# A change to a kernel

A Trainium2 kernel in Tile. Each change is traced through the code before it is run; then its result is given, and at the end why.

## The inputs

From the reference program:

~~~python
kernel_name = 'mk_adj_resnorm_d4_adj_256_c5a1b3'
~~~

The reference program's inputs, by name, type and shape:

~~~text
x: float32 [3327, 256]
adj: float32 [3327, 3327]
L0_gnn_W: float32 [256, 512]
L1_gnn_gcn_w: float32 [256, 256]
L1_gnn_gcn_b: float32 [256]
L1_gnn_ln_g: float32 [256]
L1_gnn_ln_b: float32 [256]
L1_gnn_w_in: float32 [256, 1024]
L1_gnn_conv_w: float32 [512, 4]
L1_gnn_conv_b: float32 [512]
L1_gnn_w_xp: float32 [512, 48]
L1_gnn_w_dt: float32 [16, 512]
L1_gnn_b_dt: float32 [512]
L1_gnn_A_log: float32 [512, 16]
L1_gnn_D_skip: float32 [512]
L1_gnn_w_out: float32 [512, 256]
L2_gnn_W: float32 [256, 256]
L2_gnn_attn_src: float32 [1, 256]
L2_gnn_attn_dst: float32 [1, 256]
L3_gnn_W1: float32 [64, 256]
L3_gnn_W2: float32 [64, 64]
L3_gnn_W3: float32 [64, 256]
L3_gnn_U1: float32 [2, 256, 256]
L3_gnn_U2: float32 [2, 256, 256]
L3_gnn_ln_g: float32 [256]
L3_gnn_ln_b: float32 [256]
~~~

## The kernel

This version passes the check below. Parts that the changes do not touch are left out, as marked.

~~~python
import math
from contextlib import ExitStack
import concourse.bass as bass
import concourse.tile as tile
from concourse import mybir
from concourse.masks import make_identity
from concourse._compat import with_exitstack
F32 = mybir.dt.float32
BF16 = mybir.dt.bfloat16
I32 = mybir.dt.int32
AF = mybir.ActivationFunctionType
ALU = mybir.AluOpType
AX = mybir.AxisListType
PSUM = bass.MemoryType.PSUM
P = 128
D = 256
EPS = 1e-5
JH = 13
JC = 9
JS = 6
WC = 384
DI = 512
NG = DI // P
DS = 16
DTR = 16
DA = 64
TOP_P = 0.9
NEG = -1e30
LN15 = math.log(1.5)
SEG = 104
RP0, RPT = 6, 7
TIES = 16
UNDER = 24.0
KC = 416
@with_exitstack
def gnn_kernel(ctx: ExitStack, tc: tile.TileContext, n: int, a: dict, out: bass.AP):
    nc = tc.nc
    nt = -(-n // P)
    npad = nt * P
    consts = ctx.enter_context(tc.tile_pool(name="consts", bufs=1))
    keep = ctx.enter_context(tc.tile_pool(name="keep", bufs=1))
    small = ctx.enter_context(tc.tile_pool(name="small", bufs=4))
    ident = consts.tile([P, P], F32, name="ident")
    make_identity(nc, ident)
    eps_t = consts.tile([P, 1], F32, name="eps_t")
    nc.vector.memset(eps_t, EPS)
    rdeg = consts.tile([P, nt], F32, name="rdeg")
    X = keep.tile([P, nt, D], F32, name="X")
    def load(pool, name):
        t = pool.tile(list(a[name].shape), F32, name=name)
        nc.sync.dma_start(t, a[name])
        return t
    def load_row(pool, name):
        src = a[name]
        t = pool.tile([P, D], F32, name=name)
        nc.sync.dma_start(t, bass.AP(tensor=src.tensor, offset=src.offset, ap=[[0, P], [1, D]]))
        return t
    def rstd_of(dst, var):
        std = small.tile([P, var.shape[1]], F32, name="std")
        nc.scalar.activation(std, var, AF.Sqrt, bias=eps_t)
        nc.vector.reciprocal(dst, std)
    def stats(mv, y):
        st = small.tile([P, 6], F32, name="bnst")
        nc.vector.bn_stats(st, y)
        nc.vector.bn_aggr(mv, st)
    def standardize(dst, y, mean, rstd):
        nc.vector.tensor_scalar(dst, y, mean, rstd, op0=ALU.subtract, op1=ALU.mult)
    def layernorm(dst, y):
        mv = small.tile([P, 2], F32, name="mv")
        stats(mv, y)
        rs = small.tile([P, 1], F32, name="rs")
        rstd_of(rs, mv[:, 1:2])
        standardize(dst, y, mv[:, 0:1], rs)
    def transposed(pool, psum, src, name):
        pt = psum.tile([P, D // P, P], F32, name="ps")
        for k in range(D // P):
            nc.tensor.transpose(pt[:, k, :], src[:, k * P:(k + 1) * P], ident)
        t = pool.tile([P, D // P, P], F32, name=name)
        nc.scalar.copy(t, pt)
        return t
    def aggregate(atp, psum, it, rhs, cols, jh=JH):
        acc = psum.tile([P, cols], F32, name="acc")
        for j0 in range(0, nt, jh):
            m = min(jh, nt - j0)
            at = atp.tile([P, jh, P], F32, name="at")
            nc.sync.dma_start(at[:, :m, :], a["adjT"][it][:, j0:j0 + m, :])
            for j in range(m):
                nc.tensor.matmul(acc, at[:, j, :], rhs[:, j0 + j, :],
                                 start=(j0 + j == 0), stop=(j0 + j == nt - 1))
        return acc
    def attend(pool, psum, w, rhs):
        acc = psum.tile([P, D], F32, name="acc")
        for j0 in range(0, nt, 4):
            m = min(4, nt - j0)
            pt = psum.tile([P, 4, P], F32, name="ps")
            for j in range(m):
                nc.tensor.transpose(pt[:, j, :], w[:, (j0 + j) * P:(j0 + j + 1) * P], ident)
            wt = pool.tile([P, 4, P], F32, name="wt", bufs=3)
            nc.scalar.copy(wt[:, :m, :], pt[:, :m, :])
            for j in range(m):
                nc.tensor.matmul(acc, wt[:, j, :], rhs[:, j0 + j, :],
                                 start=(j0 + j == 0), stop=(j0 + j == nt - 1))
        return acc
    with tc.tile_pool(name="l01", bufs=1) as xpool:
        X0 = xpool.tile([P, nt, D], F32, name="X0")
        with tc.tile_pool(name="l0", bufs=1) as pool, tc.tile_pool(name="l0w", bufs=2) as work, \
                tc.tile_pool(name="l0at", bufs=4) as atp, \
                tc.tile_pool(name="l0p", bufs=2, space=PSUM) as psum:
            xa = pool.tile([P, nt, D + 1], F32, name="xa")
# ... lines 110 to 112 left out
            for it in range(nt):
                xt = work.tile([P, D // P, P], F32, name="xt")
                nc.sync.dma_start(xt, a["xT"][:, :, it * P:(it + 1) * P])
                acc = aggregate(atp, psum, it, xa, D + 1)
                deg = small.tile([P, 1], F32, name="deg")
                nc.vector.tensor_scalar_add(deg, acc[:, D:D + 1], 1.0)
                nc.vector.reciprocal(rdeg[:, it:it + 1], deg)
                m = work.tile([P, D], F32, name="m")
                nc.vector.tensor_scalar_mul(m, acc[:, :D], rdeg[:, it:it + 1])
                mt = transposed(work, psum, m, "mt")
                po = psum.tile([P, D], F32, name="po")
                for k in range(4):
                    nc.tensor.matmul(po, xt[:, k, :] if k < 2 else mt[:, k - 2, :], w0[:, k, :],
                                     start=(k == 0), stop=(k == 3))
                y = work.tile([P, D], F32, name="y")
                nc.vector.tensor_add(y, po, xa[:, it, :D])
                layernorm(X0[:, it, :], y)
        with tc.tile_pool(name="l1b", bufs=1) as wpool, tc.tile_pool(name="l1aw", bufs=2) as cwork, \
                tc.tile_pool(name="l1at", bufs=3) as atp, tc.tile_pool(name="l1c", bufs=2) as ch, \
                tc.tile_pool(name="l1t", bufs=4) as tmp, tc.tile_pool(name="l1s", bufs=3) as work, \
                tc.tile_pool(name="l1p", bufs=2, space=PSUM) as psum, \
                tc.tile_pool(name="l1q", bufs=1, space=PSUM) as cpsum, \
                tc.tile_pool(name="l1y", bufs=1, space=PSUM) as ypsum:
            gw = load(wpool, "gcn_w")
            gb = wpool.tile([1, D], F32, name="gcn_b")
            nc.sync.dma_start(gb, bass.AP(tensor=a["gcn_b"].tensor, offset=a["gcn_b"].offset, ap=[[0, 1], [1, D]]))
            one = wpool.tile([1, P], F32, name="one")
            nc.vector.memset(one, 1.0)
            def by_channel(name):
                t = wpool.tile([P, D // P], F32, name=name)
                nc.sync.dma_start(t, bass.AP(tensor=a[name].tensor, offset=a[name].offset, ap=[[1, P], [P, D // P]]))
                return t
            g1, b1 = by_channel("ln1_g"), by_channel("ln1_b")
            w_in, conv_w, conv_b, w_xp, w_dt, b_dt, d_skip, w_out, A = (
                load(wpool, x) for x in
                ("w_in", "conv_w", "conv_b", "w_xp", "w_dt", "b_dt", "D_skip", "w_out", "A_log"))
            nc.scalar.activation(A, A, AF.Exp)
            nc.vector.tensor_scalar_mul(A, A, -1.0)
            carry = wpool.tile([P, DS, NG], F32, name="carry")
            nc.vector.memset(carry, 0.0)
            last = wpool.tile([P, NG, 3], F32, name="last")
            nc.vector.memset(last, 0.0)
            R = DTR + 2 * DS
            nch = -(-npad // WC)
            hTs = {}
            def scratch(name):
                return tmp.tile([P, NG, 3 + WC], F32, name="t")
            def convolve():
                for it in range(nt):
                    c, i = divmod(it * P, WC)
                    if i == 0:
                        hTs[c] = ch.tile([P, D // P, WC], F32, name="hT")
                    acc = cpsum.tile([P, D], F32, name="acc")
                    for j in range(nt):
                        if j % JC == 0:
                            m = min(JC, nt - j)
                            at = atp.tile([P, JC, P], F32, name="at")
                            nc.sync.dma_start(at[:, :m, :], a["adjT"][it][:, j:j + m, :])
                        nc.tensor.matmul(acc, at[:, j % JC, :], X0[:, j, :], start=(j == 0), stop=(j == nt - 1))
                        if j % JS == JS - 1:
                            yield it
                    m = cwork.tile([P, D], F32, name="m")
                    nc.scalar.copy(m, acc)
                    mt = transposed(cwork, cpsum, m, "mt")
                    po = cpsum.tile([P, D], F32, name="acc")
                    for k in range(2):
                        nc.tensor.matmul(po, mt[:, k, :], gw[:, k, :], start=(k == 0), stop=False)
                    nc.tensor.matmul(po, one, gb, start=False, stop=True)
                    h = cwork.tile([P, D], F32, name="h")
                    nc.scalar.activation(h, po, AF.Relu)
                    mv = small.tile([P, 2], F32, name="mv")
                    stats(mv, h)
                    rs = small.tile([P, 1], F32, name="rs")
                    rstd_of(rs, mv[:, 1:2])
                    standardize(h, h, mv[:, 0:1], rs)
                    pt = cpsum.tile([P, D // P, P], F32, name="ps")
                    for k in range(2):
                        nc.tensor.transpose(pt[:, k, :], h[:, k * P:(k + 1) * P], ident)
                        nc.scalar.activation(hTs[c][:, k, i:i + P], pt[:, k, :], AF.Identity,
                                             scale=g1[:, k:k + 1], bias=b1[:, k:k + 1])
                    yield it + 1
            stream = convolve()
            done = 0
            def pump(steps=1, tiles=0):
                nonlocal done
                while steps > 0 or done < min(tiles, nt):
                    t = next(stream, None)
                    if t is None:
                        return
                    done, steps = t, steps - 1
            def project(c, g, w):
                ps = psum.tile([P, WC], F32, name="ps")
                for k in range(2):
                    nc.tensor.matmul(ps[:, :w], w_in[:, k, g * P:(g + 1) * P], hTs[c][:, k, :w],
                                     start=(k == 0), stop=(k == 1))
                return ps[:, :w]
            def head(c):
                w = min(WC, npad - c * WC)
                xc = scratch("xc")
                nc.vector.tensor_copy(xc[:, :, :3], last)
                u = ch.tile([P, NG, WC], F32, name="u")[:, :, :w]
                for g in range(NG):
                    nc.scalar.copy(xc[:, g, 3:3 + w], project(c, g, w))
                    ug = u[:, g, :]
                    nc.vector.tensor_scalar(ug, xc[:, g, 0:w], conv_w[:, g, 0:1], conv_b[:, g:g + 1],
                                            op0=ALU.mult, op1=ALU.add)
                    for k in range(1, 4):
                        nc.vector.scalar_tensor_tensor(ug, xc[:, g, k:k + w], conv_w[:, g, k:k + 1], ug,
                                                       op0=ALU.mult, op1=ALU.add)
                nc.vector.tensor_copy(last, xc[:, :, w:w + 3])
                nc.scalar.activation(u, u, AF.Silu)
                ps = psum.tile([P, WC], F32, name="ps")
                for g in range(NG):
                    nc.tensor.matmul(ps[:R, :w], w_xp[:, g, :], u[:, g, :],
                                     start=(g == 0), stop=(g == NG - 1))
                dbc = ch.tile([R, WC], F32, name="dbc")
                nc.scalar.copy(dbc[:, :w], ps[:R, :w])
                dt = ch.tile([P, NG, WC], F32, name="dt")[:, :, :w]
                e, e1 = scratch("e")[:, :, :w], scratch("e1")[:, :, :w]
                for g in range(NG):
                    ps = psum.tile([P, WC], F32, name="ps")
                    nc.tensor.matmul(ps[:, :w], w_dt[:, g * P:(g + 1) * P], dbc[:DTR, :w],
                                     start=True, stop=True)
                    nc.scalar.activation(dt[:, g, :], ps[:, :w], AF.Identity, bias=b_dt[:, g:g + 1])
                    nc.scalar.activation(e[:, g, :], ps[:, :w], AF.Abs, bias=b_dt[:, g:g + 1])
                nc.scalar.activation(e, e, AF.Exp, scale=-1.0)
                nc.vector.tensor_scalar_add(e1, e, 1.0)
                nc.vector.scalar_tensor_tensor(e, e1, 1.0, e, op0=ALU.subtract, op1=ALU.subtract)
                nc.scalar.activation(e1, e1, AF.Ln)
                nc.vector.tensor_sub(e1, e1, e)
                nc.vector.scalar_tensor_tensor(dt, dt, 0.0, e1, op0=ALU.max, op1=ALU.add)
                du = ch.tile([P, NG, WC], F32, name="du")[:, :, :w]
                nc.vector.tensor_mul(du, dt, u)
                return u, dbc, dt, du
            def scan(dbc, dt, du, s, ys):
                w = dt.shape[2]
                bc = []
                for r in (DTR + s, DTR + DS + s):
                    ps = psum.tile([P, WC], F32, name="ps")
                    nc.tensor.matmul(ps[:, :w], ident[:R, r:r + 1].to_broadcast([R, P]), dbc[:, :w],
                                     start=True, stop=True)
                    row = work.tile([P, 1, WC], F32, name="row", bufs=4)
                    nc.scalar.copy(row[:, 0, :w], ps[:, :w])
                    bc.append(row[:, :, :w].to_broadcast([P, NG, w]))
                dA = work.tile([P, NG, WC], F32, name="dA", bufs=2)[:, :, :w]
                for g in range(NG):
                    nc.scalar.activation(dA[:, g, :], dt[:, g, :], AF.Exp, scale=A[:, g, s:s + 1])
                h = work.tile([P, NG, WC], F32, name="h")[:, :, :w]
                nc.vector.tensor_mul(h, du, bc[0])
                for g in range(NG):
                    nc.vector.tensor_tensor_scan(h[:, g, :], dA[:, g, :], h[:, g, :], initial=carry[:, s, g:g + 1],
                                                 op0=ALU.mult, op1=ALU.add)
                nc.vector.tensor_copy(carry[:, s, :], h[:, :, w - 1])
                nc.vector.tensor_mul(h, h, bc[1])
                for g in range(NG):
                    nc.tensor.matmul(ys[g][:, :w], ident, h[:, g, :], start=(s == 0), stop=(s == DS - 1))
            def tail(c, u, ys):
                w = u.shape[2]
                sz, y = scratch("sz")[:, :, :w], scratch("y")[:, :, :w]
                for g in range(NG):
                    nc.scalar.activation(sz[:, g, :], project(c, NG + g, w), AF.Silu)
                for g in range(NG):
                    nc.vector.scalar_tensor_tensor(y[:, g, :], u[:, g, :], d_skip[:, g:g + 1], ys[g][:, :w],
                                                   op0=ALU.mult, op1=ALU.add)
                nc.vector.tensor_mul(y, y, sz)
                nt_c = w // P
                xo = cwork.tile([P, WC // P, D], F32, name="xo")
                mv = small.tile([P, WC // P, 2], F32, name="mvc")
                for i in range(nt_c):
                    po = psum.tile([P, WC], F32, name="ps")[:, :D]
                    for g in range(NG):
                        nc.tensor.matmul(po, y[:, g, i * P:(i + 1) * P], w_out[:, g, :],
                                         start=(g == 0), stop=(g == NG - 1))
                    nc.vector.tensor_add(xo[:, i, :], X0[:, c * WC // P + i, :], po)
                    stats(mv[:, i, :], xo[:, i, :])
                rs = small.tile([P, WC // P], F32, name="rsc")
                rstd_of(rs[:, :nt_c], mv[:, :nt_c, 1])
                for i in range(nt_c):
                    nc.gpsimd.tensor_scalar(X[:, c * WC // P + i, :], xo[:, i, :], mv[:, i, 0:1], rs[:, i:i + 1],
                                            op0=ALU.subtract, op1=ALU.mult)
            tw = WC // P
            pump(tiles=tw + 1)
            nxt = head(0)
            for c in range(nch):
                u, dbc, dt, du = nxt
                ys = [ypsum.tile([P, WC], F32, name=f"y{g}") for g in range(NG)]
                for s in range(DS):
                    scan(dbc, dt, du, s, ys)
                    pump()
                    if s == 9 and c + 1 < nch:
                        pump(tiles=(c + 2) * tw)
                        nxt = head(c + 1)
                tail(c, u, ys)
    with tc.tile_pool(name="l2", bufs=1) as pool, tc.tile_pool(name="l2w", bufs=2) as work, \
            tc.tile_pool(name="l2p", bufs=3, space=PSUM) as psum:
        wg = load(pool, "gat_w")
        asr, ads = (load_row(pool, x) for x in ("attn_src", "attn_dst"))
        H = pool.tile([P, nt, D], F32, name="H")
        col = pool.tile([P, nt, 2], F32, name="col")
        src = pool.tile([P, npad], F32, name="src")
        mv_all = pool.tile([P, nt, 2], F32, name="mv_all")
        rs_all = pool.tile([P, nt], F32, name="rs_all")
        for it in range(nt):
            xt = transposed(work, psum, X[:, it, :], "xt")
            po = psum.tile([P, D], F32, name="acc")
            for k in range(2):
                nc.tensor.matmul(po, xt[:, k, :], wg[:, k, :], start=(k == 0), stop=(k == 1))
            nc.scalar.copy(H[:, it, :], po)
            for k, v in enumerate((asr, ads)):
                scr = work.tile([P, D], F32, name="scr")
                nc.vector.scalar_tensor_tensor(scr, H[:, it, :], 1.0, v, op0=ALU.mult, op1=ALU.mult,
                                               accum_out=col[:, it, k:k + 1])
        for j0 in range(0, nt, 4):
            m = min(4, nt - j0)
            pt = psum.tile([P, 4, P], F32, name="ps")
            for j in range(m):
                nc.tensor.transpose(pt[:, j, :], col[:, j0 + j, 0:1].to_broadcast([P, P]), ident)
            nc.scalar.copy(src[:, j0 * P:(j0 + m) * P], pt[:, :m, :].rearrange("p a b -> p (a b)"))
        for it in range(nt):
            ad = work.tile([P, n], F32, name="ad")
            nc.sync.dma_start(ad, a["adj"][it * P:(it + 1) * P, :])
            s = work.tile([P, npad], F32, name="s", bufs=3)
            if npad > n:
                nc.vector.memset(s[:, n:], 0.0)
            sn = s[:, :n]
            nc.scalar.activation(sn, src[:, :n], AF.Identity, bias=col[:, it, 1:2])
            nc.vector.scalar_tensor_tensor(sn, sn, 0.2, sn, op0=ALU.mult, op1=ALU.max)
            nc.vector.scalar_tensor_tensor(sn, ad, 0.0, sn, op0=ALU.is_gt, op1=ALU.mult)
            neg = small.tile([P, 1], F32, name="neg")
            nc.vector.reduce_max(neg, sn, axis=AX.X)
            nc.vector.tensor_scalar_mul(neg, neg, -1.0)
            nc.scalar.activation(sn, sn, AF.Exp, bias=neg)
            den = small.tile([P, 1], F32, name="den")
            nc.vector.scalar_tensor_tensor(sn, ad, 0.0, sn, op0=ALU.is_gt, op1=ALU.mult, accum_out=den)
            nc.vector.tensor_scalar_add(den, den, 1e-8)
            nc.vector.reciprocal(den, den)
            acc = attend(work, psum, s, H)
            o = work.tile([P, D], F32, name="o")
            nc.vector.tensor_scalar_mul(o, acc, den)
            ex = work.tile([P, D], F32, name="ex")
            nc.vector.tensor_scalar_min(ex, o, 0.0)
            nc.scalar.activation(ex, ex, AF.Exp)
            nc.vector.scalar_tensor_tensor(o, o, 0.0, X[:, it, :], op0=ALU.max, op1=ALU.add)
            nc.vector.scalar_tensor_tensor(X[:, it, :], ex, -1.0, o, op0=ALU.add, op1=ALU.add)
            stats(mv_all[:, it, :], X[:, it, :])
        rstd_of(rs_all, mv_all[:, :, 1])
        for it in range(nt):
            standardize(X[:, it, :], X[:, it, :], mv_all[:, it, 0:1], rs_all[:, it:it + 1])
    with tc.tile_pool(name="l3", bufs=1) as pool, tc.tile_pool(name="l3s", bufs=4) as sm:
        w1, u1, u2 = (load(pool, x) for x in ("W1", "U1", "U2"))
        w2 = pool.tile([DA, 2 * DA], F32, name="w2")
        w3 = pool.tile([P, 2, 2 * DA], F32, name="w3")
# ... lines 365 to 369 left out
        pw = pool.tile([P, 23], F32, name="pw")
        for k in range(23):
            nc.vector.memset(pw[:, k:k + 1], 2.0 ** -(k + 1))
        ones = pool.tile([P, 8 * RPT], F32, name="ones")
        nc.vector.memset(ones, 1.0)
        count = pool.tile([P, TIES], F32, name="count")
        for k in range(TIES):
            nc.vector.memset(count[:, k:k + 1], k)
        valid = pool.tile([P, 1], F32, name="valid")
        if npad > n:
            nc.vector.reduce_sum(valid, ident[:, P - (npad - n):], axis=AX.X)
            nc.vector.tensor_scalar(valid, valid, -1.0, 1.0, op0=ALU.mult, op1=ALU.add)
        else:
            nc.vector.memset(valid, 1.0)
        Xa = pool.tile([P, nt, D], F32, name="Xa")
        Xf = pool.tile([P, nt, D], F32, name="Xf")
        nseg = npad // SEG
        def keys(work, psum, xs):
            kT = pool.tile([2 * DA, half], F32, name="kT")
            for it in range(nt):
                xt = transposed(work, psum, xs[:, it, :], "xt")
                pk = psum.tile([2 * DA, P], F32, name="ps")
                for k in range(2):
                    nc.tensor.matmul(pk, w3[:, k, :], xt[:, k, :], start=(k == 0), stop=(k == 1))
                a, j = (0, it) if it * P < half else (DA, it - half // P)
                nc.scalar.copy(kT[a:a + DA, j * P:(j + 1) * P], pk[a:a + DA, :])
            return kT
        def query(work, psum, xs, it):
            xt = transposed(work, psum, xs[:, it, :], "xt")
            p1 = psum.tile([DA, P], F32, name="ps")
            for k in range(2):
                nc.tensor.matmul(p1, w1[:, k, :], xt[:, k, :], start=(k == 0), stop=(k == 1))
            q1 = work.tile([DA, P], F32, name="q1")
            nc.scalar.copy(q1, p1)
            p2 = psum.tile([2 * DA, P], F32, name="ps")
            nc.tensor.matmul(p2, w2, q1, start=True, stop=True)
            q = work.tile([2 * DA, P], F32, name="q")
            nc.scalar.copy(q, p2)
            return q
        def logits(work, psum, xs, kT, it, bufs):
            q = query(work, psum, xs, it)
            e = work.tile([P, npad], F32, name="e", bufs=bufs)
            if npad > n:
                nc.gpsimd.memset(e[:, n:], NEG)
            for c0 in range(0, half, KC):
                for a in (0, DA):
                    c = c0 + (half if a else 0)
                    w = min(KC, n - c)
                    pl = psum.tile([P, 512], F32, name="ps")
                    nc.tensor.matmul(pl[:, :w], q[a:a + DA, :], kT[a:a + DA, c0:c0 + w], start=True, stop=True)
                    nc.scalar.copy(e[:, c:c + w], pl[:, :w])
            return e
        def segment_tops(work, z):
            cand = work.tile([P, nseg * 8], F32, name="cand")
            for s in range(nseg):
                nc.vector.max(cand[:, s * 8:(s + 1) * 8], z[:, s * SEG:(s + 1) * SEG])
            return cand
        def ranked(work, cand, rounds):
            top = work.tile([P, 8 * RPT], F32, name="top")
            for r in range(rounds):
                nc.vector.max(top[:, r * 8:(r + 1) * 8], cand)
                if r + 1 < rounds:
                    nc.vector.match_replace(cand, top[:, r * 8:(r + 1) * 8], cand, NEG)
            return top
        def exponentials(e, mx, total):
            neg = sm.tile([P, 1], F32, name="neg")
            nc.vector.tensor_scalar(neg, mx, -1.0, LN15, op0=ALU.mult, op1=ALU.add)
            nc.scalar.activation(e, e, AF.Exp, bias=neg, accum_out=total)
            return neg
        def crossing(work, v, top, k, base, lim):
            cs = work.tile([P, 8 * RPT], F32, name="cs")
            nc.vector.tensor_tensor_scan(cs[:, :k], ones[:, :k], top[:, :k], initial=base, op0=ALU.mult, op1=ALU.add)
            vs = work.tile([P, 8 * RPT], F32, name="vs")
            nc.vector.scalar_tensor_tensor(vs[:, :k], cs[:, :k], lim, top[:, :k], op0=ALU.is_ge, op1=ALU.mult)
            nc.vector.reduce_max(v, vs[:, :k], axis=AX.X)
            return cs
        def limit(total):
            lim = sm.tile([P, 1], F32, name="lim")
            nc.vector.tensor_scalar_mul(lim, total, TOP_P)
            return lim
        def search_short(work, e, total, v, kept):
            top = ranked(work, segment_tops(work, e), RP0)
            k = 8 * RP0
            neg = exponentials(e, top[:, 0:1], total)
            nc.scalar.activation(top[:, :k], top[:, :k], AF.Exp, bias=neg)
            crossing(work, v, top, k, 0.0, limit(total))
            nc.vector.scalar_tensor_tensor(e, e, v, e, op0=ALU.is_ge, op1=ALU.mult, accum_out=kept)
        def search_long(work, e, total, v, kept):
            m8 = sm.tile([P, 8], F32, name="m8")
            nc.vector.max(m8, e)
            hneg = sm.tile([P, 1], F32, name="hneg")
            nc.vector.tensor_scalar(hneg, m8[:, 0:1], -0.5, LN15 / 2, op0=ALU.mult, op1=ALU.add)
            junk = work.tile([P, npad], BF16, name="ajunk", bufs=1)
            root = sm.tile([P, 1], F32, name="root")
            nc.scalar.activation(junk, e, AF.Exp, bias=hneg, scale=0.5, accum_out=root)
            exponentials(e, m8[:, 0:1], total)
            lim = limit(total)
            def t1(name):
                return sm.tile([P, 1], F32, name=name)
# ... lines 469 to 472 left out
            z = work.tile([P, npad], F32, name="z", bufs=1)
            djunk = work.tile([P, npad], BF16, name="djunk", bufs=1)
            def over(c, m):
                nc.vector.scalar_tensor_tensor(djunk, e, c, e, op0=ALU.is_ge, op1=ALU.mult, accum_out=m)
            m1, m2, sg = t1("m1"), t1("m2"), t1("sg")
            nc.scalar.activation(junk, e, AF.Sign, bias=c1, scale=-1.0, accum_out=sg)
            over(c1, m1)
            rc = t1("rc")
            nc.vector.reciprocal(rc, c1)
            na, k1 = t1("na"), t1("k1")
            nc.vector.tensor_scalar(na, m1, lim, rc, op0=ALU.subtract, op1=ALU.mult)
            nc.vector.tensor_scalar(k1, sg, -0.5, npad / 2, op0=ALU.mult, op1=ALU.add)
            den, nu, p, q = t1("den"), t1("nu"), t1("p"), t1("q")
            nc.vector.tensor_scalar(den, k1, 0.5, UNDER, op0=ALU.mult, op1=ALU.add)
# ... lines 487 to 517 left out
            r, rep = t1("r"), sm.tile([P, TIES], F32, name="rep")
# ... lines 519 to 526 left out
        def normalizer(kept, total):
            rt = sm.tile([P, 1], F32, name="rt")
            nc.vector.reciprocal(rt, total)
            f = sm.tile([P, 1], F32, name="f")
            nc.vector.tensor_scalar(f, kept, rt, 1e-12, op0=ALU.mult, op1=ALU.max)
            nc.vector.reciprocal(f, f)
            nc.vector.tensor_mul(f, f, rt)
            return f
        def attention(work, psum, dst, xs, e, total, kept):
            f = normalizer(kept, total)
            acc = attend(work, psum, e, xs)
            nc.scalar.mul(dst, acc, f)
        def top_p(work, e, total):
            lim = limit(total)
            junk = work.tile([P, n], BF16, name="junk", bufs=1)
            c = sm.tile([P, 1], F32, name="c")
            nc.vector.memset(c, 2.0 ** -7)
            d = sm.tile([P, 1], F32, name="d")
            mass = sm.tile([P, 1], F32, name="mass")
            def over():
                nc.vector.scalar_tensor_tensor(junk, e, c, e, op0=ALU.is_ge, op1=ALU.mult, accum_out=mass)
# ... lines 548 to 552 left out
            bits = sm.tile([P, 23], F32, name="bits")
# ... lines 554 to 560 left out
            ties = sm.tile([P, 1], F32, name="ties")
# ... lines 562 to 565 left out
            r = work.tile([P, n], F32, name="rank", bufs=1)
# ... lines 567 to 569 left out
            kept = sm.tile([P, 1], F32, name="kept")
            nc.vector.scalar_tensor_tensor(e, e, 1.0, r, op0=ALU.mult, op1=ALU.mult, accum_out=kept)
            return kept
        def attention_any(work, psum, dst, xs, kT, it):
            e = logits(work, psum, xs, kT, it, 1)
            m8 = sm.tile([P, 8], F32, name="m8")
            nc.vector.max(m8, e)
            total = sm.tile([P, 1], F32, name="total")
            exponentials(e, m8[:, 0:1], total)
            kept = top_p(work, e[:, :n], total)
            f = normalizer(kept, total)
            acc = attend(work, psum, e, xs)
            nc.scalar.mul(dst, acc, f)
        def diffuse(work, atp, psum, dst, xs, it):
            acc = aggregate(atp, psum, it, xs, D, 9)
            t = work.tile([P, D], F32, name="t")
            nc.vector.tensor_add(t, acc, xs[:, it, :])
            nc.vector.tensor_scalar_mul(dst, t, rdeg[:, it:it + 1])
        def finish(work, psum, it, xf2, xa2):
            pz = psum.tile([P, D], F32, name="acc")
# ... lines 590 to 593 left out
            h = work.tile([P, D], F32, name="h")
# ... lines 595 to 602 left out
        def unresolved(psum, tot_all, v_all, kept_all):
            tol = 4e-6
            a = sm.tile([P, nt], F32, name="fa", bufs=1)
            f1 = sm.tile([P, nt], F32, name="f1", bufs=1)
            f2 = sm.tile([P, nt], F32, name="f2", bufs=1)
# ... lines 608 to 614 left out
            pf = psum.tile([1, nt], F32, name="ps")
            nc.tensor.matmul(pf, ones[:, 0:1], f1, start=True, stop=True)
            fl = pool.tile([1, nt + 1], I32, name="fl")
            nc.vector.tensor_copy(fl[:, :nt], pf)
            s = sm.tile([1, 1], F32, name="fs", bufs=1)
# ... lines 620 to 622 left out
        def sums(name):
            return pool.tile([P, nt], F32, name=name)
        def one_pass(xs, search, step):
            tot_all, v_all, kept_all = sums("tot_all"), sums("v_all"), sums("kept_all")
            with tc.tile_pool(name="l3w", bufs=2) as work, tc.tile_pool(name="l3at", bufs=3) as atp, \
                    tc.tile_pool(name="l3p", bufs=3, space=PSUM) as psum:
                kT = keys(work, psum, xs)
                def ahead(it):
                    e = logits(work, psum, xs, kT, it, 3)
                    search(work, e, tot_all[:, it:it + 1], v_all[:, it:it + 1], kept_all[:, it:it + 1])
                    return e
# ... lines 634 to 641 left out
            with tc.If(bad > 0):
                for it in range(nt):
                    b = nc.values_load(fl[0:1, it:it + 1])
                    with tc.If(b > 0):
                        with tc.tile_pool(name="l3w", bufs=2) as work, tc.tile_pool(name="l3at", bufs=2) as atp, \
                                tc.tile_pool(name="l3p", bufs=3, space=PSUM) as psum:
                            step(it, work, psum, atp, lambda dst: attention_any(work, psum, dst, xs, kT, it), again=True)
        def first(it, work, psum, atp, attend_to, again=False):
            attend_to(Xa[:, it, :])
            if not again:
                diffuse(work, atp, psum, Xf[:, it, :], X, it)
        def second(it, work, psum, atp, attend_to, again=False):
            xa2 = work.tile([P, D], F32, name="xa2")
            attend_to(xa2)
            xf2 = work.tile([P, D], F32, name="xf2")
            diffuse(work, atp, psum, xf2, Xf, it)
            finish(work, psum, it, xf2, xa2)
        one_pass(X, search_short, first)
        one_pass(Xa, search_long, second)
def kernel(**inputs):
# ... lines 662 to 666 left out
    nt = -(-n // P)
    npad = nt * P
    def rows(w):
        return w.reshape(w.shape[0] // P, P, *w.shape[1:]).swapaxes(0, 1)
    x = np.pad(i["x"], ((0, npad - n), (0, 0)))
# ... lines 672 to 705 left out
    aps = {
        k: nc.dram_tensor(f"in_{k}", v.shape, mybir.dt.from_np(v.dtype), kind="ExternalInput").ap()
        for k, v in arrays.items()
    }
    out = nc.dram_tensor("out", (n, D), F32, kind="ExternalOutput").ap()
# ... lines 711 to 715 left out
~~~

## The check

Each version is built for the chip and then run in the instruction-level simulator with its race detector on. The run must end, and the outputs must be finite and agree with the reference within bounds. A version can fail by a data race, a semaphore race, a deadlock, NaN or inf, wrong values, a read of memory that it has not written, or a refusal by the build. The simulator fills memory that was never written with NaN and refuses most reads of bytes that still belong to an earlier tile. Tile gives a tile its slot at its first write; tiles of one tag take their slots in the order in which the code first writes them, while other ready work may be reordered; a deadlock over slots is found when the kernel is built.

## Change 1, to the kernel above

~~~diff
--- before.py
+++ after.py
@@ -17,8 +17,7 @@
 EPS = 1e-5
 JH = 13
 JC = 9
-JS = 6
-WC = 384
+WC = 512
 DI = 512
 NG = DI // P
 DS = 16
@@ -127,10 +126,10 @@
                 y = work.tile([P, D], F32, name="y")
                 nc.vector.tensor_add(y, po, xa[:, it, :D])
                 layernorm(X0[:, it, :], y)
-        with tc.tile_pool(name="l1b", bufs=1) as wpool, tc.tile_pool(name="l1aw", bufs=2) as cwork, \
-                tc.tile_pool(name="l1at", bufs=3) as atp, tc.tile_pool(name="l1c", bufs=2) as ch, \
-                tc.tile_pool(name="l1t", bufs=4) as tmp, tc.tile_pool(name="l1s", bufs=3) as work, \
-                tc.tile_pool(name="l1p", bufs=2, space=PSUM) as psum, \
+        with tc.tile_pool(name="l1b", bufs=1) as wpool, tc.tile_pool(name="l1aw", bufs=1) as cwork, \
+                tc.tile_pool(name="l1at", bufs=2) as atp, tc.tile_pool(name="l1c", bufs=2) as ch, \
+                tc.tile_pool(name="l1t", bufs=3) as tmp, tc.tile_pool(name="l1s", bufs=2) as work, \
+                tc.tile_pool(name="l1p", bufs=3, space=PSUM) as psum, \
                 tc.tile_pool(name="l1q", bufs=1, space=PSUM) as cpsum, \
                 tc.tile_pool(name="l1y", bufs=1, space=PSUM) as ypsum:
             gw = load(wpool, "gcn_w")
@@ -154,43 +153,55 @@
             nc.vector.memset(last, 0.0)
             R = DTR + 2 * DS
             nch = -(-npad // WC)
-            hTs = {}
-            def scratch(name):
+            tw = WC // P
+            hTs, us, szs = {}, {}, {}
+            def scratch():
                 return tmp.tile([P, NG, 3 + WC], F32, name="t")
             def convolve():
+                rest = None
                 for it in range(nt):
-                    c, i = divmod(it * P, WC)
-                    if i == 0:
-                        hTs[c] = ch.tile([P, D // P, WC], F32, name="hT")
-                    acc = cpsum.tile([P, D], F32, name="acc")
+                    cb = cpsum.tile([P, 2, D], F32, name="cb")
+                    acc, tp = cb[:, 0, :], cb[:, 1, :]
                     for j in range(nt):
                         if j % JC == 0:
                             m = min(JC, nt - j)
                             at = atp.tile([P, JC, P], F32, name="at")
                             nc.sync.dma_start(at[:, :m, :], a["adjT"][it][:, j:j + m, :])
                         nc.tensor.matmul(acc, at[:, j % JC, :], X0[:, j, :], start=(j == 0), stop=(j == nt - 1))
-                        if j % JS == JS - 1:
+                        if j % JC == JC - 1:
+                            if rest is not None:
+                                rest()
+                                rest = None
                             yield it
                     m = cwork.tile([P, D], F32, name="m")
                     nc.scalar.copy(m, acc)
-                    mt = transposed(cwork, cpsum, m, "mt")
-                    po = cpsum.tile([P, D], F32, name="acc")
+                    yield it
                     for k in range(2):
-                        nc.tensor.matmul(po, mt[:, k, :], gw[:, k, :], start=(k == 0), stop=False)
-                    nc.tensor.matmul(po, one, gb, start=False, stop=True)
+                        nc.tensor.transpose(tp[:, k * P:(k + 1) * P], m[:, k * P:(k + 1) * P], ident)
+                    mt = cwork.tile([P, D], F32, name="mt")
+                    nc.scalar.copy(mt, tp)
+                    for k in range(2):
+                        nc.tensor.matmul(acc, mt[:, k * P:(k + 1) * P], gw[:, k, :], start=(k == 0), stop=False)
+                    nc.tensor.matmul(acc, one, gb, start=False, stop=True)
                     h = cwork.tile([P, D], F32, name="h")
-                    nc.scalar.activation(h, po, AF.Relu)
+                    nc.scalar.activation(h, acc, AF.Relu)
                     mv = small.tile([P, 2], F32, name="mv")
                     stats(mv, h)
                     rs = small.tile([P, 1], F32, name="rs")
                     rstd_of(rs, mv[:, 1:2])
                     standardize(h, h, mv[:, 0:1], rs)
-                    pt = cpsum.tile([P, D // P, P], F32, name="ps")
-                    for k in range(2):
-                        nc.tensor.transpose(pt[:, k, :], h[:, k * P:(k + 1) * P], ident)
-                        nc.scalar.activation(hTs[c][:, k, i:i + P], pt[:, k, :], AF.Identity,
-                                             scale=g1[:, k:k + 1], bias=b1[:, k:k + 1])
-                    yield it + 1
+                    def rest(it=it, h=h):
+                        c, i = divmod(it * P, WC)
+                        if i == 0:
+                            hTs[c] = ch.tile([P, D // P, WC], F32, name="hT")
+                        pt = psum.tile([P, WC], F32, name="ps")
+                        for k in range(2):
+                            nc.tensor.transpose(pt[:, k * P:(k + 1) * P], h[:, k * P:(k + 1) * P], ident)
+                            nc.scalar.activation(hTs[c][:, k, i:i + P], pt[:, k * P:(k + 1) * P], AF.Identity,
+                                                 scale=g1[:, k:k + 1], bias=b1[:, k:k + 1])
+                    yield it
+                rest()
+                yield nt
             stream = convolve()
             done = 0
             def pump(steps=1, tiles=0):
@@ -208,9 +219,9 @@
                 return ps[:, :w]
             def head(c):
                 w = min(WC, npad - c * WC)
-                xc = scratch("xc")
+                xc = scratch()
                 nc.vector.tensor_copy(xc[:, :, :3], last)
-                u = ch.tile([P, NG, WC], F32, name="u")[:, :, :w]
+                u = us[c] = ch.tile([P, NG, WC], F32, name="u")[:, :, :w]
                 for g in range(NG):
                     nc.scalar.copy(xc[:, g, 3:3 + w], project(c, g, w))
                     ug = u[:, g, :]
@@ -219,90 +230,125 @@
                     for k in range(1, 4):
                         nc.vector.scalar_tensor_tensor(ug, xc[:, g, k:k + w], conv_w[:, g, k:k + 1], ug,
                                                        op0=ALU.mult, op1=ALU.add)
+                    yield None
                 nc.vector.tensor_copy(last, xc[:, :, w:w + 3])
                 nc.scalar.activation(u, u, AF.Silu)
+                sz = szs[c] = scratch()[:, :, :w]
+                for g in range(NG):
+                    nc.scalar.activation(sz[:, g, :], project(c, NG + g, w), AF.Silu)
+                yield None
                 ps = psum.tile([P, WC], F32, name="ps")
                 for g in range(NG):
                     nc.tensor.matmul(ps[:R, :w], w_xp[:, g, :], u[:, g, :],
                                      start=(g == 0), stop=(g == NG - 1))
                 dbc = ch.tile([R, WC], F32, name="dbc")
                 nc.scalar.copy(dbc[:, :w], ps[:R, :w])
-                dt = ch.tile([P, NG, WC], F32, name="dt")[:, :, :w]
-                e, e1 = scratch("e")[:, :, :w], scratch("e1")[:, :, :w]
+                yield None
+                e, e1 = scratch()[:, :, :w], scratch()[:, :, :w]
+                v = ch.tile([P, NG, WC], F32, name="v", bufs=1)[:, :, :w]
                 for g in range(NG):
                     ps = psum.tile([P, WC], F32, name="ps")
                     nc.tensor.matmul(ps[:, :w], w_dt[:, g * P:(g + 1) * P], dbc[:DTR, :w],
                                      start=True, stop=True)
-                    nc.scalar.activation(dt[:, g, :], ps[:, :w], AF.Identity, bias=b_dt[:, g:g + 1])
+                    nc.scalar.activation(v[:, g, :], ps[:, :w], AF.Identity, bias=b_dt[:, g:g + 1])
                     nc.scalar.activation(e[:, g, :], ps[:, :w], AF.Abs, bias=b_dt[:, g:g + 1])
+                yield None
                 nc.scalar.activation(e, e, AF.Exp, scale=-1.0)
                 nc.vector.tensor_scalar_add(e1, e, 1.0)
                 nc.vector.scalar_tensor_tensor(e, e1, 1.0, e, op0=ALU.subtract, op1=ALU.subtract)
                 nc.scalar.activation(e1, e1, AF.Ln)
+                yield None
                 nc.vector.tensor_sub(e1, e1, e)
-                nc.vector.scalar_tensor_tensor(dt, dt, 0.0, e1, op0=ALU.max, op1=ALU.add)
-                du = ch.tile([P, NG, WC], F32, name="du")[:, :, :w]
-                nc.vector.tensor_mul(du, dt, u)
-                return u, dbc, dt, du
-            def scan(dbc, dt, du, s, ys):
+                dt = ch.tile([P, NG, WC], F32, name="dt", bufs=1)[:, :, :w]
+                nc.vector.scalar_tensor_tensor(dt, v, 0.0, e1, op0=ALU.max, op1=ALU.add)
+                nc.vector.tensor_mul(v, dt, u)
+                yield dbc, dt, v
+            def rows(x, s):
+                dbc, dt, du = x
                 w = dt.shape[2]
                 bc = []
                 for r in (DTR + s, DTR + DS + s):
                     ps = psum.tile([P, WC], F32, name="ps")
                     nc.tensor.matmul(ps[:, :w], ident[:R, r:r + 1].to_broadcast([R, P]), dbc[:, :w],
                                      start=True, stop=True)
-                    row = work.tile([P, 1, WC], F32, name="row", bufs=4)
+                    row = work.tile([P, 1, WC], F32, name="row", bufs=3)
                     nc.scalar.copy(row[:, 0, :w], ps[:, :w])
                     bc.append(row[:, :, :w].to_broadcast([P, NG, w]))
-                dA = work.tile([P, NG, WC], F32, name="dA", bufs=2)[:, :, :w]
+                dA = work.tile([P, NG, WC], F32, name="dA")[:, :, :w]
                 for g in range(NG):
                     nc.scalar.activation(dA[:, g, :], dt[:, g, :], AF.Exp, scale=A[:, g, s:s + 1])
+                return bc, dA
+            def scan(x, s, bc, dA):
+                du = x[2]
+                w = du.shape[2]
+                db = work.tile([P, NG, WC], F32, name="db", bufs=1)[:, :, :w]
+                nc.vector.tensor_mul(db, du, bc[0])
                 h = work.tile([P, NG, WC], F32, name="h")[:, :, :w]
-                nc.vector.tensor_mul(h, du, bc[0])
                 for g in range(NG):
-                    nc.vector.tensor_tensor_scan(h[:, g, :], dA[:, g, :], h[:, g, :], initial=carry[:, s, g:g + 1],
+                    nc.vector.tensor_tensor_scan(h[:, g, :], dA[:, g, :], db[:, g, :], initial=carry[:, s, g:g + 1],
                                                  op0=ALU.mult, op1=ALU.add)
                 nc.vector.tensor_copy(carry[:, s, :], h[:, :, w - 1])
                 nc.vector.tensor_mul(h, h, bc[1])
+                return h
+            def gate(c, ys):
+                u = us[c]
+                w = u.shape[2]
                 for g in range(NG):
-                    nc.tensor.matmul(ys[g][:, :w], ident, h[:, g, :], start=(s == 0), stop=(s == DS - 1))
-            def tail(c, u, ys):
-                w = u.shape[2]
-                sz, y = scratch("sz")[:, :, :w], scratch("y")[:, :, :w]
-                for g in range(NG):
-                    nc.scalar.activation(sz[:, g, :], project(c, NG + g, w), AF.Silu)
-                for g in range(NG):
-                    nc.vector.scalar_tensor_tensor(y[:, g, :], u[:, g, :], d_skip[:, g:g + 1], ys[g][:, :w],
+                    nc.vector.scalar_tensor_tensor(u[:, g, :], u[:, g, :], d_skip[:, g:g + 1], ys[g][:, :w],
                                                    op0=ALU.mult, op1=ALU.add)
-                nc.vector.tensor_mul(y, y, sz)
-                nt_c = w // P
-                xo = cwork.tile([P, WC // P, D], F32, name="xo")
-                mv = small.tile([P, WC // P, 2], F32, name="mvc")
-                for i in range(nt_c):
+                nc.vector.tensor_mul(u, u, szs[c])
+            def back(c):
+                u = us[c]
+                m = u.shape[2] // P
+                mv = small.tile([P, tw, 2], F32, name="mvc")
+                for i in range(m):
+                    it = c * tw + i
                     po = psum.tile([P, WC], F32, name="ps")[:, :D]
                     for g in range(NG):
-                        nc.tensor.matmul(po, y[:, g, i * P:(i + 1) * P], w_out[:, g, :],
+                        nc.tensor.matmul(po, u[:, g, i * P:(i + 1) * P], w_out[:, g, :],
                                          start=(g == 0), stop=(g == NG - 1))
-                    nc.vector.tensor_add(xo[:, i, :], X0[:, c * WC // P + i, :], po)
-                    stats(mv[:, i, :], xo[:, i, :])
-                rs = small.tile([P, WC // P], F32, name="rsc")
-                rstd_of(rs[:, :nt_c], mv[:, :nt_c, 1])
-                for i in range(nt_c):
-                    nc.gpsimd.tensor_scalar(X[:, c * WC // P + i, :], xo[:, i, :], mv[:, i, 0:1], rs[:, i:i + 1],
+                    nc.vector.tensor_add(X[:, it, :], X0[:, it, :], po)
+                    stats(mv[:, i, :], X[:, it, :])
+                rs = small.tile([P, tw], F32, name="rsc")
+                rstd_of(rs[:, :m], mv[:, :m, 1])
+                for i in range(m):
+                    it = c * tw + i
+                    nc.gpsimd.tensor_scalar(X[:, it, :], X[:, it, :], mv[:, i, 0:1], rs[:, i:i + 1],
                                             op0=ALU.subtract, op1=ALU.mult)
-            tw = WC // P
-            pump(tiles=tw + 1)
-            nxt = head(0)
+            pump(tiles=tw)
+            x = None
+            for x in head(0):
+                pump()
+            pump(tiles=tw + 2)
+            nxt = rows(x, 0)
+            ys = None
             for c in range(nch):
-                u, dbc, dt, du = nxt
-                ys = [ypsum.tile([P, WC], F32, name=f"y{g}") for g in range(NG)]
+                w = us[c].shape[2]
+                ahead = None
                 for s in range(DS):
-                    scan(dbc, dt, du, s, ys)
+                    cur = nxt
+                    if s + 1 < DS:
+                        nxt = rows(x, s + 1)
+                    h = scan(x, s, *cur)
+                    if s == 0 and c:
+                        gate(c - 1, ys)
+                    if s == 0:
+                        ys = [ypsum.tile([P, WC], F32, name=f"y{g}") for g in range(NG)]
+                    for g in range(NG):
+                        nc.tensor.matmul(ys[g][:, :w], ident, h[:, g, :], start=(s == 0), stop=(s == DS - 1))
+                    if s == 0 and c:
+                        back(c - 1)
                     pump()
-                    if s == 9 and c + 1 < nch:
-                        pump(tiles=(c + 2) * tw)
-                        nxt = head(c + 1)
-                tail(c, u, ys)
+                    if s >= DS - 9 and c + 1 < nch:
+                        if ahead is None:
+                            pump(steps=0, tiles=(c + 2) * tw)
+                            ahead = head(c + 1)
+                        y = next(ahead)
+                if c + 1 < nch:
+                    x = y
+                    nxt = rows(x, 0)
+            gate(nch - 1, ys)
+            back(nch - 1)
     with tc.tile_pool(name="l2", bufs=1) as pool, tc.tile_pool(name="l2w", bufs=2) as work, \
             tc.tile_pool(name="l2p", bufs=3, space=PSUM) as psum:
         wg = load(pool, "gat_w")
~~~

### Trace

1. The diff, hunk by hunk.
- Constants: `JS` goes and `WC` becomes 512, so a `[P, WC]` F32 PSUM tile is 2048 bytes, one bank.
- Pools: `cwork` 1, `atp` 2, `tmp` 3, `work` 2, PSUM `psum` 3.
- `convolve`: one `cb` tile holds `acc` and `tp`. The final transpose moves to a deferred `rest()`, which uses tag `ps` of `psum`.
- `head` becomes a generator. It makes `sz` early; `v` and `dt` are single-buffered (`bufs=1`), and `v` later holds du.
- `scan` is split into `rows` (PE/ACT work) and `scan` (DVE work, new tag `db`).
- `tail` is split into `gate` and `back`, working in `u` and `X` directly.
- The driver runs `rows` one step ahead and advances `head(c + 1)` over the last nine steps of each chunk.

2. Sizes. `nt` is not printed. `nseg = npad // SEG` with SEG 104 suggests a multiple of 13 tiles, and KC 416 fits a half of 1664, so 26 tiles are used below: `nch` = 7, with a last chunk of w = 256. The argument in step 8 needs only `nch` of at least 2.

3. PSUM space: `ps` 3 banks, `cb` 1 (2*256*4 = 2048 bytes), `y0`..`y3` 4. That is 8, exactly what the Trainium skill gives per partition in its PSUM page.
SBUF per partition, roughly: X and X0 53248, weights and constants about 20100, `cwork` 3072, `at` 9216, `ch` 45056 (hT 8192, u 16384, dbc 4096, v 8192, dt 8192), `tmp` 24720, `work` 47104 (row 6144, dA 16384, db 8192, h 16384), `small` about 2000. The sum is near 204500, against about 212992 usable: more than 5 KiB to spare.

4. Does sharing a bank in `cb` break accumulation? The Trainium skill's PSUM page says a start flag clears the written-bits of the whole bank. The transposes into `tp` start only after `nc.scalar.copy(m, acc)`, since they read `m`; the aggregation group is finished by then. The second `acc` group starts after `nc.scalar.copy(mt, tp)`, since it reads `mt`. No two groups are open together, and the ACT reads are ordered against the PE writes by the same data. Closed by the `m` and `mt` dependencies.

5. Is `hT` complete when `head` reads it? Tile `it` yields at j = 8, j = 17, after `m`, and at its end: four steps. `done` first becomes `it` at j = 8, right after `rest()` of tile `it - 1`. So `pump(tiles=4)` leaves tiles 0 to 3 written. `rest(it=it, h=h)` binds its own tile, and the final `rest()` precedes `yield nt`. For the last chunk `(c + 2) * tw` is 28, cut to 26.
Slots: after `head(0)` and `pump(tiles=tw + 2)` the stream stands at the third yield of tile 6. Step s = 7 brings it to the third yield of tile 8; `hTs[2]` is first written at s = 9, when `head(0)` has long read `hTs[0]`. Two slots suffice.

6. `tmp`: a head takes `xc`, `sz`, `e`, `e1` from three slots, and `sz` of the current chunk stays live until `gate`. During `head(1)`, `sz(0)`, `sz(1)` and `e` fill the slots, so `e1` waits for `gate(0)`. Is that a cycle? `gate(0)` needs `us[0]`, `szs[0]` and the finished `ys`; none of these reads `e1`. Its instructions are written later but can be reordered forward. Through this tag alone no cycle is shown, though the coupling is tight.

7. `dt` with one slot. `dt(1)` is first written in the ninth piece of `head(1)`. The nine `next(ahead)` calls fall at s = 7 to 15: four for the `g` loop (7 to 10), `sz` (11), `dbc` (12), the `v`/`e` loop (13), Exp/Ln (14), `dt` and the product (15). The last reader of `dt(0)` is `rows(x, 15)`, written at s = 14. So the `dt` slot frees in order.

8. `v` with one slot. `v(1)` is first written at s = 13, by `nc.scalar.activation(v[:, g, :], ps[:, :w], AF.Identity, ...)`. But `v(0)` is du of chunk 0, and `scan` reads it through `du = x[2]` in `nc.vector.tensor_mul(db, du, bc[0])` at every s, 14 and 15 included. The write therefore waits for scan 15. Does scan 15 depend on anything behind that write?
- At s = 13 the order is `rows(x, 14)`, `scan(13)`, `pump()`, then the seventh piece of `head(1)`, which writes four `ps` tiles, g = 0..3.
- `ps` has 3 slots. Matmuls g = 0, 1, 2 can fill them. Each is released only after both of its ACT reads, and one of those writes `v(1)`, which has no slot. Tile g = 3 gets no slot.
- At s = 14, `rows(x, 15)` needs two further `ps` tiles for its B and C rows. They are of the same tag and come after g = 3 in the code, so they are first written after it.
- `scan(15)` reads `bc[0]`, the `row` copied from the first of those.

9. The cycle closes: `v(1)` waits for the release of `v(0)`; that waits for the product of scan 15; that waits for the row of `rows(x, 15)`; that waits for a `ps` slot behind g = 0..3; and those wait for the writes to `v(1)`. Reordering other ready work does not help, because the order within the tag `ps` is fixed and no slot frees. The `pump()` of s = 14 can only ask for more `ps` tiles. It is met at the first chunk boundary.

10. Remaining places. `gate` writes `u` in place with one PSUM input, `ys[g]`, and one SBUF input: legal for VectorE. `back` reads `u` at s = 0 of the next chunk, before `u` needs a third slot. The GpSimd normalisation touches only `X`, in SBUF. `db` is written before the scan reads it. No other fault appears here. The omitted lines of the later layers do not bear on this cycle.

11. Weighing: bank sharing, `hT` and space close. The single `v` slot against the `ps` queue is a circular wait on every schedule that keeps tag order, and it is found while the kernel is built, before any value is computed. The forecast is a slot deadlock between `v` and `ps` at s = 13 of the first chunk.

Verdict before the run: it deadlocks (chance of passing: 6 in 100).

### Result

The version deadlocked.

~~~text
DeadlockException: Deadlock detected!
Tile v_2820 (needed by I-2823, InstActivation from kernel.py::253) is waiting for a slot of tag 'v' (without tag= or offset=, a tile's tag is its name) of pool 'l1c' (bufs=1); all of that tag's slots are held by v_2083.
Tile ps_2833 (needed by I-2834, InstMatmult from kernel.py::251) is waiting for a slot of tag 'ps' (without tag= or offset=, a tile's tag is its name) of pool 'l1p' (bufs=3); all of that tag's slots are held by ps_2821, ps_2825, ps_2829.
Tile cb_3206 (needed by I-3209, InstMatmult from kernel.py::170) is waiting for a slot of tag 'cb' (without tag= or offset=, a tile's tag is its name) of pool 'l1q' (bufs=1); all of that tag's slots are held by cb_3044.
Tile at_3286 (needed by I-3287, InstDMACopy from kernel.py::169) is waiting for a slot of tag 'at' (without tag= or offset=, a tile's tag is its name) of pool 'l1at' (bufs=2); all of that tag's slots are held by at_3207, at_3249.
Tile h_3169 (needed by I-3170, InstActivation from kernel.py::187) is waiting for a slot of tag 'h' (without tag= or offset=, a tile's tag is its name) of pool 'l1aw' (bufs=1); all of that tag's slots are held by h_3007.
If the tiles on a line above must be live at the same time, raise bufs= for their tag or give some of them another tag.
  line 757, in kernel: with tile.TileContext(nc) as tc:
~~~

## Trying a fix

Steps 8 and 9 found it: `v_2820` waits for `v_2083`, du of chunk 0, while `ps_2833` (g = 3) waits behind `ps_2821`, `ps_2825` and `ps_2829`. The seventh piece of `head(c + 1)` has to follow `scan` 15; moving it costs no SBUF, unlike a second `v` slot.

~~~diff
--- before.py
+++ after.py
@@ -340,5 +340,5 @@
                         back(c - 1)
                     pump()
-                    if s >= DS - 9 and c + 1 < nch:
+                    if s >= DS - 7 and c + 1 < nch:
                         if ahead is None:
                             pump(steps=0, tiles=(c + 2) * tw)
@@ -346,5 +346,6 @@
                         y = next(ahead)
                 if c + 1 < nch:
-                    x = y
+                    for x in ahead:
+                        pass
                     nxt = rows(x, 0)
             gate(nch - 1, ys)
~~~

The seven calls fall at s = 9 to 15, so `v` is written after the last `ps` tiles that `scan` 15 needs; two pieces drain after the loop. `hT` keeps two slots, since `hTs[c]` was read a chunk earlier. Space is unchanged. The risk is the coupling in `tmp`: `e1` still waits for `gate(c)`, which is written later and has to be moved forward, though nothing in it needs `e1`. SBUF is close to full. Chance of passing: 82 in 100.

The patched version passed the check.

The pass confirms the cause and shows that `e1` gets its slot once `gate(c)` is moved forward; it was not run on a chip. The patch cures the fault. The text before the run says that the seventh piece "has to follow `scan` 15", which is stricter than the cycle asks. The piece has only to follow `rows(x, 15)`, which is written at s = 14 ahead of `next(ahead)` and asks for the last `ps` tiles that `scan` 15 needs. By the code the piece could therefore stand at s = 14, with `DS - 8`; that place was not run. The patch gives up writing `v` ahead of the last two scans: the seventh piece stands at s = 15 and two follow the loop. A second slot for `v` would be another place, but takes 8192 bytes of about 8500 that the trace's total leaves.

## Why change 1 failed

The rule that decides the case is the stated build rule: tiles of one tag are first written in the order in which the code writes them. Other ready work may move forward, but a later `ps` tile cannot pass an earlier one that waits.

The kernel at the top gave `dt` and `du` two slots each in `ch`, so the head of the next chunk could write its own while the scans still read the old ones.

The build stops while the instructions are being ordered, so no program exists and nothing reaches a chip.

The trace in hindsight. Steps 8 and 9 decided it, and the message names their pair of tags, `v` and `ps`.

Step 9 has one false sentence: "The `pump()` of s = 14 can only ask for more `ps` tiles". With the trace's 26 tiles the stream has made 27 yields before s = 0, so s = 14 brings yield 42, the second of tile 10. That stretch runs j = 9 to 17 and asks for one `at` tile and no `ps`; the `rest()` ran at s = 13. The cycle does not need the sentence. Step 10's "touches only `X`" is also inexact: the GpSimd instruction reads `mv` and `rs` too, which are likewise in SBUF, so its conclusion stands.

The 26 tiles are inferred, not printed. Step 6 left the coupling in `tmp` as tight but without a cycle. The patched version keeps those three slots and passed, which bears that out.

To carry over. When a software-pipelined stage writes a single-buffered tile, find the last reader of the previous one, and check whether that reader still needs a slot of a tag whose earlier tiles are released only by the blocked write.
